# Pacing of the first indirect row fetches in the typed layer and the relation layer with filler work on GpSimd

A Trainium2 kernel in raw Bass, reviewed for correctness before it was run.

## The reference

~~~python
import numpy as np
import jax
import jax.numpy as jnp
def _softmax(x, axis=-1):
    return jax.nn.softmax(x, axis=axis)
def _gelu(x):
    return jax.nn.gelu(x, approximate=True)
def _silu(x):
    return jax.nn.silu(x)
def _sigmoid(x):
    return jax.nn.sigmoid(x)
def _layernorm(x, axis=-1, eps=1e-05):
    m = jnp.mean(x, axis=axis, keepdims=True)
    v = jnp.var(x, axis=axis, keepdims=True)
    return (x - m) / jnp.sqrt(v + eps)
def _scatter_add(tgt, idx, src, axis=0):
    return tgt.at[idx].add(src)
def _segment_sum(src, seg, n):
    return jax.ops.segment_sum(src, seg, n)
kernel_name = 'mk_gnn_preln_d4_gnn_r16_87b0ba'
def setup_inputs(seed: int=0):
    np.random.seed(seed)
    _w = jnp.asarray
    def _rec_inputs():
        import jax
        import jax.numpy as jnp
        _gk = jax.random.key(seed)
        x = 0.0001712 + 1 * jax.random.normal(jax.random.fold_in(_gk, 1), (6250, 16), jnp.float32)
        _s = jax.random.randint(jax.random.fold_in(_gk, 2), (100000,), 0, 6250, jnp.int32)
        _d = jax.random.randint(jax.random.fold_in(_gk, 3), (100000,), 0, 6250, jnp.int32)
        _loop = jnp.arange(6250, dtype=jnp.int32)
        src = jnp.concatenate([_s, _d, _loop])
        dst = jnp.concatenate([_d, _s, _loop])
        _o = jnp.argsort(dst, stable=True)
        src = src[_o]
        dst = dst[_o]
        edge_attr_16 = -0.00010739 + 0.99994 * jax.random.normal(jax.random.fold_in(_gk, 12), (206250, 16), jnp.float32)
        edge_type_8 = jax.random.randint(jax.random.fold_in(_gk, 14), (206250,), 0, 8, jnp.int32)
        edge_type_90 = jax.random.randint(jax.random.fold_in(_gk, 15), (206250,), 0, 90, jnp.int32)
        return (x, src, dst, edge_attr_16, edge_type_8, edge_type_90)
    x, src, dst, edge_attr_16, edge_type_8, edge_type_90 = _rec_inputs()
    def _L0_gnn_setup():
        import jax, jax.numpy as jnp
        import numpy as np
        N = 3125
        E = 25000
        IN_CH = 16
        SLOPE = 0.01
        def leaky(v):
            return jnp.where(v > 0, v, SLOPE * v)
        def gcn_conv(x, src, dst, W, b, n):
            h = x @ W
            deg = jnp.zeros((n,), x.dtype).at[dst].add(1.0) + 1.0
            dinv = jax.lax.rsqrt(deg)
            norm = dinv[src] * dinv[dst]
            agg = jax.ops.segment_sum(h[src] * norm[:, None], dst, num_segments=n)
            agg = agg + h * (dinv * dinv)[:, None]
            return agg + b
        key = jax.random.key(seed)
        ks = jax.random.split(key, 24)
        def w(k, i, o):
            return jax.random.normal(k, (i, o), jnp.float32) / np.sqrt(i)
        inp = {'x': jax.random.normal(ks[0], (N, IN_CH), jnp.float32), 'edge_index': jax.random.randint(ks[1], (2, E), 0, N, jnp.int64), 'enc_W0': w(ks[2], IN_CH, 64), 'enc_b0': jnp.zeros((64,), jnp.float32), 'enc_W1': w(ks[3], 64, 128), 'enc_b1': jnp.zeros((128,), jnp.float32), 'enc_W2': w(ks[4], 128, 64), 'enc_b2': jnp.zeros((64,), jnp.float32), 'lat_W0': w(ks[5], 64, 32), 'lat_b0': jnp.zeros((32,), jnp.float32), 'lat_W1': w(ks[6], 32, 3), 'lat_b1': jnp.zeros((3,), jnp.float32), 'dfc_W0': w(ks[7], 3, 32), 'dfc_b0': jnp.zeros((32,), jnp.float32), 'dfc_W1': w(ks[8], 32, 64), 'dfc_b1': jnp.zeros((64,), jnp.float32), 'dec_W0': w(ks[9], 64, 128), 'dec_b0': jnp.zeros((128,), jnp.float32), 'dec_W1': w(ks[10], 128, 64), 'dec_b1': jnp.zeros((64,), jnp.float32), 'dec_W2': w(ks[11], 64, IN_CH), 'dec_b2': jnp.zeros((IN_CH,), jnp.float32)}
        return inp
    _L0_gnn_all = _L0_gnn_setup()
    _L0_gnn_in = {k: v for k, v in _L0_gnn_all.items() if k in ('enc_W0', 'enc_b0', 'enc_W1', 'enc_b1', 'enc_W2', 'enc_b2', 'lat_W0', 'lat_b0', 'lat_W1', 'lat_b1', 'dfc_W0', 'dfc_b0', 'dfc_W1', 'dfc_b1', 'dec_W0', 'dec_b0', 'dec_W1', 'dec_b1', 'dec_W2', 'dec_b2')}
    del _L0_gnn_all
    def _L1_gnn_setup():
        import jax, jax.numpy as jnp
        import numpy as np
        N_NODES = 6250
        N_EDGES = 62500
        MSG_DIM = 16
        HID_DIM = 16
        N_EDGE_TYPE = 8
        key = jax.random.key(seed)
        ks = jax.random.split(key, 9)
        features = jax.random.normal(ks[0], (N_NODES, HID_DIM), dtype=jnp.float32)
        edge_src = jax.random.randint(ks[1], (N_EDGES,), 0, N_NODES, dtype=jnp.int32)
        edge_dst = jax.random.randint(ks[2], (N_EDGES,), 0, N_NODES, dtype=jnp.int32)
        edge_type = jax.random.randint(ks[3], (N_EDGES,), 0, N_EDGE_TYPE, dtype=jnp.int32)
        edge_emb = jax.random.normal(ks[4], (N_EDGE_TYPE, MSG_DIM * HID_DIM), dtype=jnp.float32) * 0.1
        s = 1.0 / np.sqrt(HID_DIM)
        w_ih = jax.random.uniform(ks[5], (3 * HID_DIM, MSG_DIM), minval=-s, maxval=s, dtype=jnp.float32)
        w_hh = jax.random.uniform(ks[6], (3 * HID_DIM, HID_DIM), minval=-s, maxval=s, dtype=jnp.float32)
        b_ih = jax.random.uniform(ks[7], (3 * HID_DIM,), minval=-s, maxval=s, dtype=jnp.float32)
        b_hh = jax.random.uniform(ks[8], (3 * HID_DIM,), minval=-s, maxval=s, dtype=jnp.float32)
        return {'features': features, 'edge_src': edge_src, 'edge_dst': edge_dst, 'edge_type': edge_type, 'edge_emb': edge_emb, 'w_ih': w_ih, 'w_hh': w_hh, 'b_ih': b_ih, 'b_hh': b_hh}
    _L1_gnn_all = _L1_gnn_setup()
    _L1_gnn_in = {k: v for k, v in _L1_gnn_all.items() if k in ('edge_emb', 'w_ih', 'w_hh', 'b_ih', 'b_hh')}
    del _L1_gnn_all
    def _L2_gnn_setup():
        import jax, jax.numpy as jnp
        import numpy as np
        N_NODES = 62500
        key = jax.random.key(seed)
        k1, k2, k3 = jax.random.split(key, 3)
        x = jax.random.normal(k1, (N_NODES, 16), dtype=jnp.float32)
        edge_index = jax.random.randint(k2, (2, 250000), 0, N_NODES, dtype=jnp.int64)
        W = jax.random.normal(k3, (16, 16), dtype=jnp.float32) * (1.0 / np.sqrt(16.0))
        b = jnp.zeros((16,), dtype=jnp.float32)
        return {'x': x, 'edge_index': edge_index, 'W': W, 'b': b}
    _L2_gnn_all = _L2_gnn_setup()
    _L2_gnn_in = {k: v for k, v in _L2_gnn_all.items() if k in ('W', 'b')}
    del _L2_gnn_all
    def _L3_gnn_setup():
        import jax, jax.numpy as jnp
        import numpy as np
        N, E, IN, OUT, R, B = (3125, 50000, 16, 16, 90, 30)
        key = jax.random.key(seed)
        ks = jax.random.split(key, 9)
        h = jax.random.normal(ks[0], (N, IN), dtype=jnp.float32)
        he = jax.random.normal(ks[1], (E, IN), dtype=jnp.float32)
        Ws = jax.random.normal(ks[2], (OUT, IN), dtype=jnp.float32) * 0.1
        Wa = jax.random.normal(ks[3], (1, 3 * OUT), dtype=jnp.float32) * 0.1
        weight = jax.random.normal(ks[4], (B, IN, OUT), dtype=jnp.float32) * 0.1
        w_comp = jax.random.normal(ks[5], (R, B), dtype=jnp.float32) * 0.1
        src = jax.random.randint(ks[6], (E,), 0, N)
        dst = jax.random.randint(ks[7], (E,), 0, N)
        rel_type = jax.random.randint(ks[8], (E,), 0, R)
        return {'h': h, 'he': he, 'Ws': Ws, 'Wa': Wa, 'weight': weight, 'w_comp': w_comp, 'src': src, 'dst': dst, 'rel_type': rel_type}
    _L3_gnn_all = _L3_gnn_setup()
    _L3_gnn_in = {k: v for k, v in _L3_gnn_all.items() if k in ('Ws', 'Wa', 'weight', 'w_comp')}
    del _L3_gnn_all
    return {'x': x, 'src': src, 'dst': dst, 'edge_attr_16': edge_attr_16, 'edge_type_8': edge_type_8, 'edge_type_90': edge_type_90, 'L0_gnn_enc_W0': _L0_gnn_in['enc_W0'], 'L0_gnn_enc_b0': _L0_gnn_in['enc_b0'], 'L0_gnn_enc_W1': _L0_gnn_in['enc_W1'], 'L0_gnn_enc_b1': _L0_gnn_in['enc_b1'], 'L0_gnn_enc_W2': _L0_gnn_in['enc_W2'], 'L0_gnn_enc_b2': _L0_gnn_in['enc_b2'], 'L0_gnn_lat_W0': _L0_gnn_in['lat_W0'], 'L0_gnn_lat_b0': _L0_gnn_in['lat_b0'], 'L0_gnn_lat_W1': _L0_gnn_in['lat_W1'], 'L0_gnn_lat_b1': _L0_gnn_in['lat_b1'], 'L0_gnn_dfc_W0': _L0_gnn_in['dfc_W0'], 'L0_gnn_dfc_b0': _L0_gnn_in['dfc_b0'], 'L0_gnn_dfc_W1': _L0_gnn_in['dfc_W1'], 'L0_gnn_dfc_b1': _L0_gnn_in['dfc_b1'], 'L0_gnn_dec_W0': _L0_gnn_in['dec_W0'], 'L0_gnn_dec_b0': _L0_gnn_in['dec_b0'], 'L0_gnn_dec_W1': _L0_gnn_in['dec_W1'], 'L0_gnn_dec_b1': _L0_gnn_in['dec_b1'], 'L0_gnn_dec_W2': _L0_gnn_in['dec_W2'], 'L0_gnn_dec_b2': _L0_gnn_in['dec_b2'], 'L1_gnn_edge_emb': _L1_gnn_in['edge_emb'], 'L1_gnn_w_ih': _L1_gnn_in['w_ih'], 'L1_gnn_w_hh': _L1_gnn_in['w_hh'], 'L1_gnn_b_ih': _L1_gnn_in['b_ih'], 'L1_gnn_b_hh': _L1_gnn_in['b_hh'], 'L2_gnn_W': _L2_gnn_in['W'], 'L2_gnn_b': _L2_gnn_in['b'], 'L3_gnn_Ws': _L3_gnn_in['Ws'], 'L3_gnn_Wa': _L3_gnn_in['Wa'], 'L3_gnn_weight': _L3_gnn_in['weight'], 'L3_gnn_w_comp': _L3_gnn_in['w_comp']}
def reference(x, src, dst, edge_attr_16, edge_type_8, edge_type_90, L0_gnn_enc_W0, L0_gnn_enc_b0, L0_gnn_enc_W1, L0_gnn_enc_b1, L0_gnn_enc_W2, L0_gnn_enc_b2, L0_gnn_lat_W0, L0_gnn_lat_b0, L0_gnn_lat_W1, L0_gnn_lat_b1, L0_gnn_dfc_W0, L0_gnn_dfc_b0, L0_gnn_dfc_W1, L0_gnn_dfc_b1, L0_gnn_dec_W0, L0_gnn_dec_b0, L0_gnn_dec_W1, L0_gnn_dec_b1, L0_gnn_dec_W2, L0_gnn_dec_b2, L1_gnn_edge_emb, L1_gnn_w_ih, L1_gnn_w_hh, L1_gnn_b_ih, L1_gnn_b_hh, L2_gnn_W, L2_gnn_b, L3_gnn_Ws, L3_gnn_Wa, L3_gnn_weight, L3_gnn_w_comp):
    import jax
    import jax.numpy as jnp
    def _L0_gnn_ref(x, edge_index, enc_W0, enc_b0, enc_W1, enc_b1, enc_W2, enc_b2, lat_W0, lat_b0, lat_W1, lat_b1, dfc_W0, dfc_b0, dfc_W1, dfc_b1, dec_W0, dec_b0, dec_W1, dec_b1, dec_W2, dec_b2):
        import jax, jax.numpy as jnp
        import numpy as np
        N = 3125
        E = 25000
        IN_CH = 16
        SLOPE = 0.01
        def leaky(v):
            return jnp.where(v > 0, v, SLOPE * v)
        def gcn_conv(x, src, dst, W, b, n):
            h = x @ W
            deg = jnp.zeros((n,), x.dtype).at[dst].add(1.0) + 1.0
            dinv = jax.lax.rsqrt(deg)
            norm = dinv[src] * dinv[dst]
            agg = jax.ops.segment_sum(h[src] * norm[:, None], dst, num_segments=n)
            agg = agg + h * (dinv * dinv)[:, None]
            return agg + b
        src, dst = (edge_index[0], edge_index[1])
        n = x.shape[0]
        h = leaky(gcn_conv(x, src, dst, enc_W0, enc_b0, n))
        h = leaky(gcn_conv(h, src, dst, enc_W1, enc_b1, n))
        h = leaky(gcn_conv(h, src, dst, enc_W2, enc_b2, n))
        h = leaky(h @ lat_W0 + lat_b0)
        h = h @ lat_W1 + lat_b1
        h = leaky(h @ dfc_W0 + dfc_b0)
        h = leaky(h @ dfc_W1 + dfc_b1)
        h = leaky(gcn_conv(h, src, dst, dec_W0, dec_b0, n))
        h = leaky(gcn_conv(h, src, dst, dec_W1, dec_b1, n))
        h = leaky(gcn_conv(h, src, dst, dec_W2, dec_b2, n))
        return jnp.tanh(h)
    def _L1_gnn_ref(features, edge_src, edge_dst, edge_type, edge_emb, w_ih, w_hh, b_ih, b_hh):
        import jax, jax.numpy as jnp
        import numpy as np
        N_NODES = 6250
        N_EDGES = 62500
        MSG_DIM = 16
        HID_DIM = 16
        N_EDGE_TYPE = 8
        n_nodes = features.shape[0]
        A = edge_emb[edge_type].reshape(-1, MSG_DIM, HID_DIM)
        h_src = features[edge_src]
        msg = jnp.einsum('emh,eh->em', A, h_src)
        m = jax.ops.segment_sum(msg, edge_dst, num_segments=n_nodes)
        gi = m @ w_ih.T + b_ih
        gh = features @ w_hh.T + b_hh
        i_r, i_z, i_n = jnp.split(gi, 3, axis=-1)
        h_r, h_z, h_n = jnp.split(gh, 3, axis=-1)
        r = jax.nn.sigmoid(i_r + h_r)
        z = jax.nn.sigmoid(i_z + h_z)
        n = jnp.tanh(i_n + r * h_n)
        h_new = (1.0 - z) * n + z * features
        return h_new
    def _L2_gnn_ref(x, edge_index, W, b):
        import jax, jax.numpy as jnp
        import numpy as np
        N_NODES = 62500
        n = x.shape[0]
        row, col = (edge_index[0], edge_index[1])
        h = x @ W
        deg = jax.ops.segment_sum(jnp.ones_like(col, dtype=h.dtype), col, num_segments=n) + 1.0
        dinv = jax.lax.rsqrt(deg)
        norm = dinv[row] * dinv[col]
        msgs = h[row] * norm[:, None]
        agg = jax.ops.segment_sum(msgs, col, num_segments=n)
        out = agg + h * (dinv * dinv)[:, None] + b
        return out
    def _L3_gnn_ref(h, he, Ws, Wa, weight, w_comp, src, dst, rel_type):
        import jax, jax.numpy as jnp
        import numpy as np
        N, E, IN, OUT, R, B = (3125, 50000, 16, 16, 90, 30)
        n_nodes, in_dim = h.shape
        num_bases, _, out_dim = weight.shape
        num_rels = w_comp.shape[0]
        V = weight.reshape(in_dim, num_bases, out_dim)
        W_rel = jnp.matmul(w_comp, V).reshape(num_rels, in_dim, out_dim)
        h_src = h[src]
        z_src = h_src @ Ws.T
        z_dst = h[dst] @ Ws.T
        z_e = he @ Ws.T
        e = jnp.concatenate([z_src, z_e, z_dst], axis=1) @ Wa.T
        msg = jnp.einsum('ei,eio->eo', h_src, W_rel[rel_type]) * e
        h_out = jax.ops.segment_sum(msg, dst, num_segments=n_nodes)
        return h_out
    edge_index = jnp.stack([src, dst])
    h = jnp.maximum(_layernorm(x, axis=-1), 0.0)
    x = x + _L0_gnn_ref(h, edge_index, L0_gnn_enc_W0, L0_gnn_enc_b0, L0_gnn_enc_W1, L0_gnn_enc_b1, L0_gnn_enc_W2, L0_gnn_enc_b2, L0_gnn_lat_W0, L0_gnn_lat_b0, L0_gnn_lat_W1, L0_gnn_lat_b1, L0_gnn_dfc_W0, L0_gnn_dfc_b0, L0_gnn_dfc_W1, L0_gnn_dfc_b1, L0_gnn_dec_W0, L0_gnn_dec_b0, L0_gnn_dec_W1, L0_gnn_dec_b1, L0_gnn_dec_W2, L0_gnn_dec_b2)
    h = jnp.maximum(_layernorm(x, axis=-1), 0.0)
    x = x + _L1_gnn_ref(h, src, dst, edge_type_8, L1_gnn_edge_emb, L1_gnn_w_ih, L1_gnn_w_hh, L1_gnn_b_ih, L1_gnn_b_hh)
    h = jnp.maximum(_layernorm(x, axis=-1), 0.0)
    x = x + _L2_gnn_ref(h, edge_index, L2_gnn_W, L2_gnn_b)
    h = jnp.maximum(_layernorm(x, axis=-1), 0.0)
    x = x + _L3_gnn_ref(h, edge_attr_16, L3_gnn_Ws, L3_gnn_Wa, L3_gnn_weight, L3_gnn_w_comp, src, dst, edge_type_90)
    return x
_drawn_inputs = setup_inputs
def setup_inputs(seed=0):
    import zlib
    import numpy as np
    out = dict(_drawn_inputs(seed))
    spreads = {'L0_gnn_enc_b0': (0.0, 0.8),
     'L0_gnn_enc_b1': (0.0, 0.8),
     'L0_gnn_enc_b2': (0.0, 2.0),
     'L0_gnn_lat_b0': (0.0, 2.0),
     'L0_gnn_lat_b1': (0.0, 1.204),
     'L0_gnn_dfc_b0': (0.0, 1.157),
     'L0_gnn_dfc_b1': (0.0, 1.253),
     'L0_gnn_dec_b0': (0.0, 0.8),
     'L0_gnn_dec_b1': (0.0, 0.282),
     'L0_gnn_dec_b2': (0.0, 0.8),
     'L2_gnn_b': (0.0, 0.1)}
    factors = {'L0_gnn_enc_W0': 3.242,
     'L0_gnn_enc_W1': 5.829,
     'L0_gnn_lat_W0': 3.206,
     'L1_gnn_b_hh': 2.74}
    for name, (base, spread) in spreads.items():
        noise = np.random.default_rng([zlib.crc32(name.encode()), seed]).standard_normal(out[name].shape)
        drawn = base * np.exp(spread * noise) if base else spread * noise
        out[name] = jnp.asarray(drawn.astype(out[name].dtype))
    for name, factor in factors.items():
        out[name] = (out[name] * factor).astype(out[name].dtype)
    return out
~~~

## The kernel before

This version passed the check below.

Parts that the change does not touch are left out, as marked.

~~~python
import concourse.bass as bass
from concourse import mybir
from contextlib import ExitStack
F32, BF16, F16, I32, U32 = mybir.dt.float32, mybir.dt.bfloat16, mybir.dt.float16, mybir.dt.int32, mybir.dt.uint32
FP8, U8 = mybir.dt.float8e4, mybir.dt.uint8
ALU = mybir.AluOpType
ACT = mybir.ActivationFunctionType
AX = mybir.AxisListType
P = 128
N, E, F = 6250, 206250, 16
NT = -(-N // P)
NP = NT * P
SUP = 8
BODY = 2 * SUP
ITS = -(-E // (P * BODY))
ET = ITS * BODY
EP = ET * P
SG = ET // SUP
SE = SUP * P
MROWS = NP + 2 * 64
R8, R90 = 8, 90
CH = 448
NCH = NP // CH
RING = 4
TG = 7
EPS = 1e-5
SLOPE = 0.01
WIN = 64
GD = 16
NG = NP // GD
GC = CH // GD
WINDOWS = ((0, 6), (2, 11), (5, 15), (8, 16), (12, 16))
KT = len(WINDOWS)
SLOTS = KT * P
SUB = 32
NSUB = -(-EP // (SUB * P))
COLS = NT * GD
CW = NT * max(b - a for a, b in WINDOWS)
HD = GD // 2
BG = 4
QG = 2
QT = QG * KT
NB = NG // BG
BC = GC // BG
UNIT = 16.0
TOP = 14
TINY, HUGE = 2.0 ** -100, 2.0 ** 100
H_TOP = 4.0
NEVER = -1.0e6
KK = 8
STACKS = -(-NT // KK)
GROUPS = NT // TG
HALVES = 2
HE = SE // HALVES
GJ = -(-NP // (KK * P))
LASTK = NP // KK - (GJ - 1) * P
ROWS6 = LASTK + KK
QR = P // 4
HSCALE = 2.0 ** 11
FAR = -32768.0
RC = F + 1
XW = 7 * F
XC = R90 * RC
LEAD1, DIRECT1, ROWS_AHEAD = 3, 80, 12
PLAIN, LEAD, DIRECT = 11, 2, 96
SPLIT_FROM = 4
FIRST_TILES = 12
BEYOND = 1 << 20
STEP = 8.0
HIT = 2.0 ** -6
NEAR = 1 / 8.25 ** 2
class Counted:
    def __init__(self, nc, name):
        self.sem = nc.alloc_semaphore(name)
# ... lines 75 to 79 left out
class Looped:
    def __init__(self, nc, name, per=1, step=1):
        self.sem, self.per, self.step, self.n0 = nc.alloc_semaphore(name), per, step, 0
# ... lines 83 to 96 left out
def program(nc, t, wcols, out):
    pe, dve, act, pool, sp = nc.tensor, nc.vector, nc.scalar, nc.gpsimd, nc.sync
    engines = [pe.engine, dve.engine, act.engine, pool.engine, sp.engine]
    life = ExitStack()
    turns = nc.alloc_semaphore("turns")
    def hold(eng, sem, value):
        eng.wait_ge(sem, value)
        eng.sem_inc(turns, 1)
    done = {e: Counted(nc, f"done_{n}") for e, n in ((pe, "pe"), (dve, "dve"), (act, "act"), (pool, "pool"))}
    s_load = Counted(nc, "loaded")
    def step(eng, ins):
        return done[eng].by(ins)
    def link(eng, ins):
        tok = step(eng, ins)
        need(eng, tok)
        return tok
    def sb(stack, name, shape, dt=F32):
        return stack.enter_context(nc.sbuf_tensor(name, list(shape), dt))
    def banks(stack, name, n):
        return [stack.enter_context(nc.psum_tensor(f"{name}{b}", [P, 512], F32)) for b in range(n)]
    adj = nc.dram_tensor("adj", (NCH, P, NT * CH), FP8).ap()
    rec_dram = nc.dram_tensor("edge_records", (EP + SLOTS, 2), F32).ap()
    h_dram = nc.dram_tensor("h_rows", (NP, F), F32).ap()
    keys_dram = nc.dram_tensor("src_div8_mod8_rows", (2, EP), F16).ap()
    key2_dram, key1_dram = keys_dram[0:1, :], keys_dram[1:2, :]
    last_dram = nc.dram_tensor("last_keys", (2 * SG, 4, HE), F16).ap()
    i1_dram = nc.dram_tensor("typed_rows_8", (P, ET), I32).ap()
    t1_dram = nc.dram_tensor("typed_table_8", (NP * R8, F), F32).ap()
    i3_dram = nc.dram_tensor("typed_rows_90", (P, ET), I32).ap()
    t3_dram = nc.dram_tensor("typed_table_90", (NP * R90, RC), F32).ap()
    type3_dram = nc.dram_tensor("type_90_row", (1, EP), F16).ap()
    term_dram = nc.dram_tensor("edge_terms", (P, ET), F32).ap()
    u_dram = nc.dram_tensor("u_row", (1, 3 * F), F32).ap()
    m1_dram = nc.dram_tensor("m1_rows", (MROWS, 2, 2 * F), F32).ap()
    m3_dram = nc.dram_tensor("m3_rows", (MROWS, 2, 2 * F), F32).ap()
    v_dram = {c: nc.dram_tensor(f"v_rows{c}", (NP, c), F32).ap() for c in (F, 64)}
    s_dram = {c: nc.dram_tensor(f"s_rows{c}", (MROWS, c), F32).ap() for c in (F, 64)}
    rel_dram = nc.dram_tensor("rel_flat", (F, R90, F), F32).ap()
    X = sb(life, "X", [P, NT, F])
    W = sb(life, "W", [P, t["wpack"].shape[1]])
    I128 = sb(life, "I128", [P, P])
    dloc = sb(life, "dloc", [P, ET])
    baseI = sb(life, "baseI", [P, SG], I32)
    dinvN = sb(life, "dinvN", [P, NT])
    iotaP = sb(life, "iotaP", [P, 1])
    iotaPi = sb(life, "iotaPi", [P, 1], I32)
    iota128 = sb(life, "iota128", [P, P])
    H = sb(life, "H", [P, NT, F])
    q1 = sb(life, "q1", [P, NT, F])
    mean = sb(life, "mean", [P, NT])
    var = sb(life, "var", [P, NT])
    rel = sb(life, "rel", [R90, 3, 256], BF16)
    t_u = sb(life, "t_u", [P, 3 * F])
    path = sb(life, "path", [P, 1], I32)
    onerow = sb(life, "onerow", [1, P])
    bad = sb(life, "bad", [P, 4])
    allones = sb(life, "allones", [P, P])
    build_or_wx = sb(life, "build_or_wx", [P, NG + CW // 2 + P + 1])
    goff = build_or_wx[0:1, 0:NG].bitcast(I32)
    iotaC = build_or_wx[:, NG:NG + CW // 2].bitcast(F16)
    spread = build_or_wx[:, NG + CW // 2:NG + CW // 2 + P]
    ones16 = sb(life, "ones16", [P, 32], F16)
    diag = sb(life, "diag", [P, P // 2], FP8)
    latent_w = sb(life, "latent_w", [32, 32])[:, :]
    latent_b = sb(life, "latent_b", [32, 1])[:, :]
    growth = sb(life, "growth", [1, 10])
    def w(name):
        if not isinstance(name, str):
            return name
        r, c0, c1 = wcols[name]
        return W[0:r, c0:c1]
    def over(ap, n):
        return ap.rearrange("p (a o) -> p a o", o=1).to_broadcast([ap.shape[0], ap.shape[1], n])
    def under(ap, n):
        return ap.rearrange("p (o a) -> p o a", o=1).to_broadcast([ap.shape[0], n, ap.shape[1]])
    def spread_of(tiles):
        h, q = H[:, tiles, :], q1[:, tiles, :]
        link(dve, dve.tensor_reduce(mean[:, tiles], X[:, tiles, :], AX.X, ALU.add))
        link(dve, dve.scalar_tensor_tensor(h, over(mean[:, tiles], F), -1.0 / F, X[:, tiles, :], ALU.mult, ALU.add))
        link(dve, dve.tensor_tensor(q, h, h, ALU.mult))
        return link(dve, dve.tensor_reduce(var[:, tiles], q, AX.X, ALU.add))
    def norm_of_spread(tok):
        need(dve, tok)
        need(act, link(dve, dve.tensor_scalar(var[:, :], var[:, :], 1.0 / F, EPS, ALU.mult, ALU.add)))
        need(dve, step(act, act.activation(var[:, :], var[:, :], ACT.Sqrt)))
        link(dve, dve.reciprocal(var[:, :], var[:, :]))
        return link(dve, dve.scalar_tensor_tensor(H[:, :, :], H[:, :, :], 0.0, over(var[:, :], F), ALU.max, ALU.mult))
    def norm(x_tok):
        need(dve, x_tok)
        link(dve, dve.tensor_reduce(mean[:, :], X[:, :, :], AX.X, ALU.add))
        link(dve, dve.tensor_scalar(mean[:, :], mean[:, :], 1.0 / F, None, ALU.mult))
        link(dve, dve.tensor_tensor(H[:, :, :], X[:, :, :], over(mean[:, :], F), ALU.subtract))
        link(dve, dve.tensor_tensor(q1[:, :, :], H[:, :, :], H[:, :, :], ALU.mult))
        link(dve, dve.tensor_reduce(var[:, :], q1[:, :, :], AX.X, ALU.add))
        need(act, link(dve, dve.tensor_scalar(var[:, :], var[:, :], 1.0 / F, EPS, ALU.mult, ALU.add)))
        need(dve, step(act, act.activation(var[:, :], var[:, :], ACT.Sqrt)))
        link(dve, dve.reciprocal(var[:, :], var[:, :]))
        return link(dve, dve.scalar_tensor_tensor(H[:, :, :], H[:, :, :], 0.0, over(var[:, :], F), ALU.max, ALU.mult))
    ring = [sb(life, f"ring{r}", [P, NT, CH], FP8) for r in range(RING)]
    dinvB = sb(life, "dinvB", [P, NP])
    build = ExitStack()
    RB, OB, CB = 4, 4, 3
    recs_in = [sb(build, f"recs{i}", [P, BG, KT, 2]) for i in range(RB)]
    lo16 = [sb(build, f"lo16_{i}", [P, BG * KT], F16) for i in range(2)]
    iotaQ = sb(build, "iotaQ", [P, P, QT], F16)
    C0, C4 = (NT * (WINDOWS[j][1] - WINDOWS[j][0]) for j in (0, KT - 1))
    colsF = sb(build, "colsF", [P, C0])
    firstof = sb(build, "firstof", [P, BG, KT])
    offset = [sb(build, f"offset{i}", [P, BG, KT]) for i in range(2)]
    keys4 = [sb(build, f"keys4_{i}", [P, C4], FP8) for i in range(OB)]
    keys0 = [sb(build, f"keys0_{i}", [P, C0], FP8) for i in range(OB // 2)]
    lows = [sb(build, f"lows{i}", [P, P, QT], F16) for i in range(3)]
    keys = [sb(build, f"keys{i}", [P, KT - 1, CW], F16) for i in range(OB)]
    part_deg = sb(build, "part_deg", [P, 2 * CH])
    zf = sb(build, "zf", [P, ET])
    deg_sum = sb(build, "deg_sum", [P, 1])
    third = sb(build, "third", [P, 2 * CH // P])
    desk = [sb(build, f"desk{i}", [P, ET], I32) for i in range(2)]
    c0, c1 = wcols["enc0"][1], wcols["dfc1"][2]
    b0, b1 = wcols["enc_b1"][1], wcols["dec_b1"][2]
    absW = sb(build, "absW", [P, c1 - c0])
    absB = sb(build, "absB", [P, b1 - b0])
    absL = sb(build, "absL", [32, 33])
    vecs = sb(build, "vecs", [P, 7, 2])
    q1_words = q1[:, :, :].rearrange("p t f -> p (t f)")
    junk, dlast = q1_words[:, 0:SG], q1_words[0:1, SG:2 * SG].bitcast(I32)
# ... lines 223 to 225 left out
    cells = [build.enter_context(nc.psum_tensor(f"cells{i}", [P, 2, 512], F32)) for i in range(CB)]
    degs = build.enter_context(nc.psum_tensor("degs", [P, 512], F32))
    degN = degs[:, CH:CH + NT]
    spreadN = build.enter_context(nc.psum_tensor("spreadN", [P, 512], F32))
    s_in_rec = [nc.alloc_semaphore(f"rec_in{i}") for i in range(RB)]
    s_hot = nc.alloc_semaphore("onehots_made")
    s_act_hot = nc.alloc_semaphore("act_onehots_made")
    s_offset = nc.alloc_semaphore("offsets_made")
    s_lo = nc.alloc_semaphore("lows_cast")
    s_cell = nc.alloc_semaphore("cells_counted")
    s_evict = nc.alloc_semaphore("cells_kept")
    s_diag = nc.alloc_semaphore("diagonal_added")
    s_kept = [nc.alloc_semaphore(f"chunk_stored{r}") for r in range(RING)]
    s_part = nc.alloc_semaphore("degree_parts")
    s_partc = nc.alloc_semaphore("degree_parts_copied")
    s_deg = nc.alloc_semaphore("degrees_summed")
    s_root = nc.alloc_semaphore("degree_roots")
    s_dinv = nc.alloc_semaphore("dinv_made")
    s_wide = nc.alloc_semaphore("dinv_spread")
    s_widec = nc.alloc_semaphore("dinv_spread_kept")
    s_ask, s_limit, s_limitc = (nc.alloc_semaphore(f"limits_{x}") for x in ("asked", "multiplied", "copied"))
    s_checked = nc.alloc_semaphore("edges_checked")
    s_var, s_varc = nc.alloc_semaphore("variances"), nc.alloc_semaphore("variance_roots")
# ... lines 249 to 307 left out
    FIRST_BELOW = 24
# ... lines 309 to 363 left out
    LIMITS, CHECK, SORTED = (16, 28, 40), 4, 80
    size = lambda name, rows: absW[0:rows, wcols[name][1] - c0:wcols[name][2] - c0]
    bias = lambda name: absB[0:wcols[name][0], wcols[name][1] - b0:wcols[name][1] - b0 + 1]
    ENDS = (("enc2", P, 3, 64), ("dfc1", 32, 6, 64), ("dec1", P, 4, 64), ("dec2", 64, 2, F))
# ... lines 368 to 444 left out
    DEG_MM, DEG_COPY, DEG_SUM, DEG_ROOT, DEG_INV, DEG_WIDE = 15, 17, 19, 20, 25, (26, 32)
    ROOT = ACT.Abs_reciprocal_sqrt
    PT = 2 * CH // P
    WIDE = ((0, 4), (4, PT))
# ... lines 449 to 468 left out
    def make_onehots():
        for g in range(NG):
# ... lines 471 to 486 left out
            for j, (a, b) in enumerate(WINDOWS[:KT - 1]):
                if j == 0 and g % 3 == 2:
                    continue
                C = (b - a) * NT
# ... lines 491 to 512 left out
    FIRST, LAST = ([f(j for j, (a, b) in enumerate(WINDOWS) if a < (h + 1) * HD and b > h * HD) for h in range(2)] for f in (min, max))
# ... lines 514 to 582 left out
    AHEAD = 2
# ... lines 584 to 717 left out
    def gru_step(tag, sums, c, h_turned, reload):
        gru = ExitStack()
        C = sums.shape[1]
        pair = sb(gru, tag + "gru_pair", [P, NT, C])
        M = sb(gru, tag + "gru_m", [P, NT, F])
        MT = sb(gru, tag + "gru_MT", [P, STACKS, P])
        gates = sb(gru, tag + "gru_gates", [P, NT, 2 * F])
        new = pair[:, :, 2 * F:3 * F] if C == 4 * F else sb(gru, tag + "gru_new", [P, NT, F])[:, :, :]
        made = gru.enter_context(nc.psum_tensor(tag + "gru_made", [P, STACKS, 512], F32))
# ... lines 727 to 768 left out
    def finish(tag, l3, sums, counts):
        C = sums.shape[1]
        both = sb(l3, f"{tag}M", [P, NT, C])
        M = [both[:, :, i * 2 * F:(i + 1) * 2 * F] for i in range(C // (2 * F))]
# ... lines 773 to 790 left out
    def general_degrees():
# ... lines 792 to 799 left out
        hist = s.enter_context(nc.psum_tensor("gen_hist", [P, 512], F32))
# ... lines 801 to 828 left out
    def layers_general(h_tok):
        tag = "g_"
        def dense_scope(name):
            s = ExitStack()
            return dict(
                Y=sb(s, f"{name}_Y", [P, NP]),
# ... lines 835 to 965 left out
        def split_matrix(T, r, src):
# ... lines 967 to 969 left out
            link(dve, dve.tensor_tensor(T[:, 2, :], r, T[:, 1, :], ALU.subtract))
        emb = sb(life, "emb", [R8, 3, 256], BF16)
        matrices = ExitStack()
        relO, relT = (sb(matrices, f"gen_rel{x}", [R90, 256]) for x in "OT")
# ... lines 974 to 999 left out
        def table_from_Y(d, name, Fi, Fo, toks, layer=None, leaky=False):
            ps = d["ps"]
            ready = [] if layer else list(toks)
            PER = 2
# ... lines 1004 to 1094 left out
    def layers_fast(h_tok):
# ... lines 1096 to 1104 left out
        s_used = nc.alloc_semaphore("chunk_used")
        s_chunk = [nc.alloc_semaphore(f"chunk_in{r}") for r in range(RING + 2)]
# ... lines 1107 to 1124 left out
        def dense_scope(name, tables=2, Fo=64):
            s = ExitStack()
            ps = banks(s, f"{name}_ps", 8)
            return dict(
                T=[sb(s, f"{name}_T{i}", [P, NT, 2 * Fo], F16) for i in range(tables)],
# ... lines 1130 to 1135 left out
                Y=[sb(s, f"{name}_Y{i}", [P, 2 * CH]) for i in range(4)],
# ... lines 1137 to 1337 left out
        def edge_terms(s):
            BT = 8
# ... lines 1340 to 1459 left out
        def typed_layer(x_spread, HT):
            s = ExitStack()
            kinds = ["table" if k >= LEAD1 and (k - LEAD1 + 1) * DIRECT1 // (SG - LEAD1) > (k - LEAD1) * DIRECT1 // (SG - LEAD1) else "matmul" for k in range(SG)]
            PK = [k for k in range(SG) if kinds[k] == "matmul"]
            GK = [k for k in range(SG) if kinds[k] == "table"]
            n = len(PK)
            after = [[g for g, k in enumerate(GK) if PK[i] < k and (i + 1 == n or k < PK[i + 1])] for i in range(n)]
            RG = 8
# ... lines 1468 to 1482 left out
            G = [sb(s, f"G{b}", [P, SUP, 2, F], F16) for b in range(2)]
            tyh = [sb(s, f"tyh{b}", [P, SUP, R8], F16) for b in range(2)]
            dsth = [sb(s, f"dsth{b}", [P, SUP, WIN], F16) for b in range(2)]
            dstw = [sb(s, f"dstw{b}", [P, SUP, WIN]) for b in range(3)]
            rows = [sb(s, f"rows{b}", [P, SUP, F]) for b in range(RG)]
            byt = [behind[:, 0:WIN], sb(s, "byt1", [P, WIN])[:, :]]
            sums = [behind[:, WIN + h * F:WIN + (h + 1) * F] for h in range(3)] + [sb(s, "sums3", [P, F])[:, :]]
            whole = [sb(s, f"whole{h}", [P, 2 * F]) for h in range(4)]
            iota8 = sb(s, "iota8", [P, R8], I32)
            Y = HT[:, :, :].rearrange("p b c -> p (b c)")
# ... lines 1493 to 1505 left out
            for x in whole:
                blank = step(pool, pool.memset(x[:, F:2 * F], 0.0))
            act.wait_ge(*blank)
            assert len(stage) == -(-NT // 4)
            iota_ready = step(pool, pool.iota(iota8[:, :], pattern=[[1, R8]], base=0, channel_multiplier=0))
            def turn_rows(h_tok):
                pe.wait_ge(*h_tok)
                for b in range(STACKS):
                    m = min(KK, NT - b * KK)
                    ins = pe.transpose(ps_g[b // 4][0:m * F, b % 4 * P:(b % 4 + 1) * P], H[:, b * KK:b * KK + m, :].rearrange("p t f -> p (t f)"), I128[:, :])
                    if b == 3:
                        dve.wait_ge(*c_t.by(ins))
                        first = c_tabd.by(dve.tensor_copy(Y[:, 0:4 * P], ps_g[0][:, :]))
                tok = c_t.by(ins)
                act.wait_ge(*tok)
                act.activation(Y[:, 4 * P:(STACKS - 1) * P], ps_g[1][:, 0:(STACKS - 5) * P], ACT.Copy)
                return first, c_tab.by(act.activation(Y[0:m * F, (STACKS - 1) * P:STACKS * P], ps_g[1][0:m * F, (STACKS - 5) * P:(STACKS - 4) * P], ACT.Copy))
            def make_table(turned):
                four = [ps_f, ps_t, ps_m, ps_a]
                kept = []
                pe.wait_ge(*turned[0])
                pe.wait_ge(*blocks_ready)
                for i, b in enumerate(range(0, NT, 4)):
                    m = min(4, NT - b)
                    if i >= 4:
                        pe.wait_ge(*kept[i - 4])
                    if b == 4 * KK:
                        pe.wait_ge(*turned[1])
                    k0 = b % KK * F
                    tok = c_t.by(pe.matmul(four[i % 4][:, 0:m * P], Y[k0:k0 + m * F, b // KK * P:(b // KK + 1) * P],
                                           blocks[k0:k0 + m * F, b % KK * P:(b % KK + m) * P], start=True, stop=True, tile_position=(k0, 0)))
                    to, fro = stage[i][:, 0:m, :], four[i % 4][:, 0:m * P].rearrange("p (t c) -> p t c", c=P)
                    if i % 2:
                        act.wait_ge(*tok)
                        kept.append(c_tab.by(act.activation(to, fro, ACT.Copy)))
                    else:
                        dve.wait_ge(*tok)
                        kept.append(c_tabd.by(dve.tensor_copy(to, fro)))
                    sp.wait_ge(*kept[-1])
                    s_tab.by(sp.dma_start(t1_dram[b * P * R8:(b + m) * P * R8, :].rearrange("(t p k) o -> p t (k o)", p=P, k=R8), to), 16)
                return kept, tok
            def load_keys(i):
                b = i % 3
                if i >= 3:
                    sp.wait_ge(*hot_tok[i - 3])
                e = slice(PK[i] * SE, (PK[i] + 1) * SE)
                k_in[b].by(sp.dma_start(krow[b][:, :], key2_dram[:, e].to_broadcast([P, SE])), 16)
                rows8 = last_dram[2 * PK[i]:2 * PK[i] + 2].rearrange("h r e -> (h r) e").rearrange("r (q e) -> r q e", q=1)
                keys_tok[i] = k_in[b].by(sp.dma_start(klast[b][:, :], rows8.to_broadcast([8, LASTK, HE])), 16)
            def fetch_rows(g):
                b, k = g % RG, GK[g]
                if g == 0:
                    pool.wait_ge(*index_ready)
                    pool.wait_ge(s_tab.sem, s_tab.n)
                if g >= RG:
                    pool.wait_ge(*a_tok[g - RG])
                for j in range(SUP):
                    r_tok_[g] = r_in[b].by(pool.indirect_dma_start(
                        rows[b][:, j, :], None, t1_dram, bass.IndirectOffsetOnAxis(ap=idxA[:, k * SUP + j:k * SUP + j + 1], axis=0)), 16)
            def make_hot(i):
                b = i % 2
                dve.wait_ge(*keys_tok[i])
                if i >= 2:
                    dve.wait_ge(*gat[i - 2, HALVES - 1])
                for j in range(GJ - 1):
                    dve.tensor_scalar(hot[b][:, j, :], krow[i % 3][:, :], w("at_key")[:, j:j + 1], None, ALU.is_equal)
                hot_tok[i] = c_hot.by(dve.tensor_scalar(hot[b][:, GJ - 1, 0:HE], klast[i % 3][:, :], w("at_key")[:, GJ - 1:GJ], None, ALU.is_equal))
            def gather(i):
                b = i % 2
                pe.wait_ge(*hot_tok[i])
                if i:
                    pe.wait_ge(*selt[i - 1, HALVES - 1])
                for g in range(2 * HALVES):
                    at = slice(QR * g, QR * g + ROWS6)
                    pe.matmul(ps_g[g][:, 0:HE], last[at, :], hot[b][at, GJ - 1, 0:HE], start=True, stop=False, tile_position=(QR * g, 0))
                for h in range(HALVES):
                    for p in range(2):
                        for j in range(GJ - 1):
                            ins = pe.matmul(ps_g[2 * h + p][:, 0:HE], parts[p][:, j, :], hot[b][:, j, h * HE:(h + 1) * HE], start=False, stop=j == GJ - 2)
                    gat[i, h] = c_gat.by(ins)
                    if i and h == 0:
                        fold_tok[i - 1] = gat[i, h]
                        keep_rows(i - 1)
                    act.wait_ge(*gat[i, h])
                    for p in range(2):
                        selt[i, h] = c_sel.by(act.activation(sel[b][2 * h + p][:, :], ps_g[2 * h + p][:, 0:HE], ACT.Relu))
            def fold_rows(i):
                pe.wait_ge(*selt[i, HALVES - 1])
                if i:
                    pe.wait_ge(*G_tok[i - 1])
                for j in range(SUP):
                    h, q = j // (SUP // HALVES), j % (SUP // HALVES)
                    for p in range(2):
                        c = (2 * j + p) * F
                        ins = pe.matmul(ps_f[:, c:c + F], sel[i % 2][2 * h + p][:, q * P:(q + 1) * P], fold[:, :], start=True, stop=True)
                if i + 1 == n:
                    fold_tok[i] = c_fold.by(ins)
            def keep_rows(i):
                act.wait_ge(*fold_tok[i])
                if i >= 2:
                    act.wait_ge(*typed_tok[i - 2])
                G_tok[i] = c_G.by(act.activation(G[i % 2][:, :, :, :], ps_f[:, 0:2 * P].rearrange("p (e z f) -> p e z f", z=2, f=F), ACT.Copy))
            def make_typed(i):
                b, k = i % 2, PK[i]
                if i >= 2:
                    dve.wait_ge(*typed_tok[i - 2])
                    dve.wait_ge(*byt_tok[i - 2])
                dve.tensor_tensor(dsth[b][:, :, :], under(iota128[:, 0:WIN], SUP), over(dloc[:, k * SUP:(k + 1) * SUP], WIN), ALU.is_equal)
                dve.wait_ge(*c_typed.by(dve.tensor_tensor(tyh[b][:, :, :], under(iota8[:, :], SUP), over(t8A[:, k * SUP:(k + 1) * SUP], R8), ALU.is_equal)))
                dve.wait_ge(*G_tok[i])
                for p in range(2):
                    gp = G[b][:, :, p, :].rearrange("p e (o f) -> p e o f", o=1).to_broadcast([P, SUP, R8, F])
                    ty = tyh[b][:, :, :].rearrange("p e (r o) -> p e r o", o=1).to_broadcast([P, SUP, R8, F])
                    typed_tok[i] = c_typed.by(dve.tensor_tensor(typed[b][:, p, :, :, :], gp, ty, ALU.mult))
            def sum_types(i):
                b = i % 2
                if i == n:
                    sum_rows_behind(n - 1)
                    message(n - 1)
# ... lines 1625 to 1664 left out
            def row_sums(g):
# ... lines 1666 to 1669 left out
                for j in range(SUP):
                    z = j % 2 * WIN
                    ins = pe.matmul(ps_a[z:z + WIN, 0:F], dstw[g % 3][:, j, :], rows[g % RG][:, j, :], start=j < 2, stop=j >= SUP - 2, tile_position=(0, z))
                return ins
            def keep_sums(k, ready, turn=0):
# ... lines 1675 to 1783 left out
        def relation_layer(x_spread, terms, wx, w_ready):
            s = ExitStack()
            flat = [ring[r][:, :, :].rearrange("p k d -> p (k d)") for r in range(RING)]
            HOT = GJ * SE
# ... lines 1788 to 1795 left out
            ST = len(stage)
# ... lines 1797 to 1802 left out
            EK = [k for k in range(SG) if kinds[k] != "table"]
            GK = [k for k in range(SG) if kinds[k] == "table"]
# ... lines 1805 to 1807 left out
            RG, RT, MC = 6, 12, 2 * F + 1
# ... lines 1809 to 1816 left out
            G = [sb(s, f"l3_G{b}", [P, SUP, F]) for b in range(2)]
# ... lines 1818 to 1820 left out
            msg = [sb(s, f"l3_msg{b}", [P, SUP, 2 * F]) for b in range(3)]
            rows = [sb(s, f"l3_rows{b}", [P, SUP, MC + 1]) for b in range(RG)]
            W34 = SUP * (MC + 1)
            table_rows = [flat[3].bitcast(F32)[:, b * W34:(b + 1) * W34].rearrange("p (e c) -> p e c", e=SUP) for b in range(RT - RG)]
            table_rows += [x[:, :, :] for x in rows]
            sums = [sb(s, f"l3_sums{h}", [P, 2 * F]) for h in range(2)]
# ... lines 1827 to 1859 left out
                    bank = bank3[i % 3][:, :].bitcast(BF16)
                    if i >= 3:
                        pe.wait_ge(*kept[i - 3])
                    for m in range(TG):
                        ins = pe.transpose(bank[0:XW, m * P:(m + 1) * P], Hx[:, b + m, :], I16[:, :])
                    act.wait_ge(*c_xt.by(ins))
                    kept.append(c_xkept.by(act.activation(HxT[:, b * P:(b + TG) * P], bank[0:XW, 0:TG * P], ACT.Copy)))
                pe.wait_ge(*kept[-1])
                pe.wait_ge(*w_ready)
            def table_tile(m):
                bank3 = [ps_g[0], ps_g[1], ps_f]
                for j in range(3):
                    c = slice(j * XC // 3, (j + 1) * XC // 3)
                    if m:
                        pe.wait_ge(*tab_tok[m - 1, j])
                    tok = c_t.by(pe.matmul(bank3[j][:, 0:XC // 3], HxT[:, m * P:(m + 1) * P], wx[:, c], start=True, stop=True))
                    if m < FIRST_TILES and j == 1:
                        dve.wait_ge(*tok)
                        if m >= ST:
                            dve.wait_ge(*stored_tok[m - ST])
                        tab_tok[m, j] = c_x.by(dve.tensor_copy(stage[m % ST][:, c], bank3[j][:, 0:XC // 3]))
                    else:
                        act.wait_ge(*tok)
                        if m >= ST and j == 0:
                            act.wait_ge(*stored_tok[m - ST])
                        tab_tok[m, j] = c_tab.by(act.activation(stage[m % ST][:, c], bank3[j][:, 0:XC // 3], ACT.Copy))
                for j in range(1, 3):
                    sp.wait_ge(*tab_tok[m, j])
                stored_tok[m] = s_tab[m % ST].by(sp.dma_start(t3_dram[m * P * R90:(m + 1) * P * R90, :].rearrange("(p r) c -> p (r c)", p=P), stage[m % ST]), 16)
            def load_edges(i):
                b, k = i % 2, EK[i]
                if i >= 2:
                    sp.wait_ge(*ty_tok[i - 2])
                e = slice(k * SE, (k + 1) * SE)
                keys_tok[i] = k_in[b].by(sp.dma_start(trow[b][:, :], type3_dram[:, e].to_broadcast([R90, SE])), 16)
                if by_matmul[i]:
                    k_in[b].by(sp.dma_start(krow[b][:, :], key2_dram[:, e].to_broadcast([P, SE])), 16)
                    k_in[b].by(sp.dma_start(klast[b][0:LASTK, :], key2_dram[:, e].to_broadcast([LASTK, SE])), 16)
                    keys_tok[i] = k_in[b].by(sp.dma_start(klast[b][LASTK:ROWS6, :], key1_dram[:, e].to_broadcast([KK, SE])), 16)
            def fetch_plain_rows(r):
                b = r % RG
                if r >= RG:
                    pool.wait_ge(*slot_free[r - RG])
                for j in range(SUP):
                    r_tok_[r] = r_in[RT - RG + b].by(pool.indirect_dma_start(
                        rows[b][:, j, 0:F], None, h_dram, bass.IndirectOffsetOnAxis(ap=srcA[:, r * SUP + j:r * SUP + j + 1], axis=0)), 16)
            def fetch_table_rows(g):
                b, k = g % RT, GK[g]
                if g == 0:
                    pool.wait_ge(*index_ready)
                    for m in range(NT - ST, NT):
                        pool.wait_ge(*stored_tok[m])
                if g >= RT:
                    pool.wait_ge(*a_tok[GK[g - RT]])
                elif g >= RT - RG:
                    pool.wait_ge(*slot_free[max(r for r in range(PLAIN) if r % RG == g - (RT - RG))])
                for j in range(SUP):
                    rt_tok[g] = r_in[b].by(pool.indirect_dma_start(
                        table_rows[b][:, j, 0:RC], None, t3_dram, bass.IndirectOffsetOnAxis(ap=idxA[:, k * SUP + j:k * SUP + j + 1], axis=0)), 16)
            def make_hot(i):
                b = i % 2
                dve.wait_ge(*keys_tok[i])
                if by_matmul[i]:
                    if i >= 2 and by_matmul[i - 2]:
                        dve.wait_ge(*gat[i - 2, HALVES - 1])
                    else:
                        for m in range(NT - ST, NT):
                            if m % ST >= 3:
                                dve.wait_ge(*stored_tok[m])
                        dve.wait_ge(*c_x.by(dve.memset(hot[b][:, GJ - 1, :], 0.0)))
                    for j in range(GJ - 1):
                        dve.tensor_scalar(hot[b][:, j, :], krow[b][:, :], w("at_key")[:, j:j + 1], None, ALU.is_equal)
                    hot_tok[i] = c_hot.by(dve.tensor_scalar(
                        hot[b][0:ROWS6, GJ - 1, :], klast[b][:, :], w("at_key")[0:ROWS6, GJ - 1:GJ], None, ALU.is_equal))
                if i >= 3:
                    dve.wait_ge(*w_tok[i - 3, SUP // 2 - 1])
                ty_tok[i] = c_ty.by(dve.tensor_scalar(tyh[i % 3][:, :], trow[b][:, :], iotaP[0:R90, :], None, ALU.is_equal))
            def make_dst(tile, k, tok):
                if tok:
                    dve.wait_ge(*tok)
                return c_dst.by(dve.tensor_tensor(tile, under(iota128[:, 0:WIN], SUP), over(dloc[:, k * SUP:(k + 1) * SUP], WIN), ALU.is_equal))
            def gather(i, h):
                b = i % 2
                pe.wait_ge(*hot_tok[i])
                for p in range(2):
                    if (p, "sel") in selt:
                        pe.wait_ge(*selt[p, "sel"])
                    for j in range(GJ):
                        ins = pe.matmul(ps_g[p][:, 0:HE], parts[p][:, j, :], hot[b][:, j, h * HE:(h + 1) * HE],
                                        start=j == 0, stop=j == GJ - 1)
                    gat[i, h] = c_gat.by(ins)
                    act.wait_ge(*gat[i, h])
                    if p == 0 and i >= 2 and by_matmul[i - 2]:
                        act.wait_ge(*fold_tok[i - 2])
                    selt[p, "sel"] = selt[i, h] = c_sel.by(act.activation(sel[b][2 * h + p][:, :], ps_g[p][:, 0:HE], ACT.Relu))
            def fold_rows(i):
                pe.wait_ge(*selt[i, HALVES - 1])
                if i and by_matmul[i - 1]:
                    pe.wait_ge(*G_tok[i - 1])
                for j in range(SUP):
                    h, q = j // (SUP // HALVES), j % (SUP // HALVES)
                    for p in range(2):
                        ins = pe.matmul(ps_f[:, j * F:(j + 1) * F], sel[i % 2][2 * h + p][:, q * P:(q + 1) * P], fold[:, :], start=p == 0, stop=p == 1)
                fold_tok[i] = c_fold.by(ins)
            def keep_rows(i):
                act.wait_ge(*fold_tok[i])
                if i >= 2:
                    act.wait_ge(*prod_tok[i - 2, SUP // 2 - 1])
                    act.wait_ge(*e_tok[i - 2])
                G_tok[i] = c_G.by(act.activation(G[i % 2][:, :, :], ps_f[:, 0:SUP * F].rearrange("p (e c) -> p e c", c=F), ACT.Copy, scale=1.0 / HSCALE))
            def expand(i, between=()):
                pe.wait_ge(*ty_tok[i])
                for q in range(SUP // 2):
                    if q == SUP // 4:
                        for m in between:
                            table_tile(m)
                    if i:
                        pe.wait_ge(*prod_tok[i - 1, q])
                    for j in (2 * q, 2 * q + 1):
# ... lines 1979 to 1982 left out
            def messages(i):
# ... lines 1984 to 1986 left out
                else:
                    rows_of, tok = rows[i % RG][:, :, 0:F], r_tok_[i]
                dve.wait_ge(*tok)
                dve.wait_ge(*c_e.by(dve.tensor_tensor(ua[b][:, :, :], rows_of, under(t_u[:, 0:F], SUP), ALU.mult)))
# ... lines 1991 to 2015 left out
            def weigh_rows(g):
                rows, k = table_rows[g % RT], GK[g]
                dve.wait_ge(*rt_tok[g])
                dve.wait_ge(*c_e.by(dve.tensor_tensor(eG[g % 2][:, :], rows[:, :, F], termA[:, k * SUP:(k + 1) * SUP], ALU.add)))
# ... lines 2020 to 2028 left out
            def put_sums(k):
# ... lines 2030 to 2035 left out
                C = F if kinds[k] != "table" else RC
# ... lines 2037 to 2040 left out
            TILES = [0] + [FIRST_TILES + 4 * i for i in range(PLAIN - 1)] + [NT]
# ... lines 2042 to 2051 left out
            for i in range(n + 2):
# ... lines 2053 to 2086 left out
                if i >= 2:
# ... lines 2088 to 2090 left out
                    for g in after[i - 2]:
                        k = GK[g]
                        add_up(k, dstG[g % 4], table_rows[g % RT], MC, rows_tok[g], dstg_tok[g])
                        put_sums(k)
            need(sp, *[(x.sem, x.n) for x in o_out])
# ... lines 2096 to 2125 left out
    for sem in unused_by_general:
        nc.release_semaphore(sem)
    for c, n in before:
        c.n = n
    with nc.Else():
        layers_general(h_tok)
    life.close()
def layout(inputs):
    import numpy as np
# ... lines 2135 to 2174 left out
    d["gru_rows"] = np.stack([np.tile(np.concatenate([bi, zero]), KK), np.tile(np.concatenate([bh[0:2 * F], zero, bh[2 * F:]]), KK)])
    ws = {
# ... lines 2177 to 2180 left out
        "gcn": np.concatenate([a["L2_gnn_W"]] * 2), "gcn_b_row": np.tile(a["L2_gnn_b"], 512 // F)[None], "dec_b2_row": np.tile(g("dec_b2"), 512 // F)[None], "emb": a["L1_gnn_edge_emb"],
# ... lines 2182 to 2184 left out
    A = a["L1_gnn_edge_emb"].reshape(R8, F, F)
# ... lines 2186 to 2192 left out
    ws["enc0_row"] = np.tile(g("enc_b0"), TG)[None]
    ws["dfc1_w"] = g("dfc_W1")
    ws["dfc1_row"] = np.tile(g("dfc_b1"), TG)[None]
# ... lines 2196 to 2209 left out
def kernel(**inputs):
# ... lines 2211 to 2214 left out
    t = {k: nc.dram_tensor(f"in_{k}", v.shape, mybir.dt.from_np(v.dtype), kind="ExternalInput").ap() for k, v in arrays.items()}
    out = nc.dram_tensor("out_x", (P, NT * F), F32, kind="ExternalOutput").ap()
# ... lines 2217 to 2220 left out
~~~

## The change

In both edge layers, the first row fetches have no earlier consumer to wait for, so GpSimd issues their indirect DMAs as fast as it can. The change spaces them out by putting a small GpSimd memset of a scratch tile, `pause`, after each indirect DMA. It does this only while the row ring is first being filled (`g < RG`, `g < RT`). Later groups are already paced by their waits on consumers, and no data that the layers use is touched.

~~~diff
--- before.py
+++ after.py
@@ -159,8 +159,9 @@
     diag = sb(life, "diag", [P, P // 2], FP8)
     latent_w = sb(life, "latent_w", [32, 32])[:, :]
     latent_b = sb(life, "latent_b", [32, 1])[:, :]
     growth = sb(life, "growth", [1, 10])
+    pause = sb(life, "pause", [P, 128])
     def w(name):
         if not isinstance(name, str):
             return name
         r, c0, c1 = wcols[name]
@@ -1561,8 +1562,10 @@
                     pool.wait_ge(*a_tok[g - RG])
                 for j in range(SUP):
                     r_tok_[g] = r_in[b].by(pool.indirect_dma_start(
                         rows[b][:, j, :], None, t1_dram, bass.IndirectOffsetOnAxis(ap=idxA[:, k * SUP + j:k * SUP + j + 1], axis=0)), 16)
+                    if g < RG:
+                        pool.memset(pause[:, :], 0.0)
             def make_hot(i):
                 b = i % 2
                 dve.wait_ge(*keys_tok[i])
                 if i >= 2:
@@ -1915,8 +1918,10 @@
                     pool.wait_ge(*slot_free[max(r for r in range(PLAIN) if r % RG == g - (RT - RG))])
                 for j in range(SUP):
                     rt_tok[g] = r_in[b].by(pool.indirect_dma_start(
                         table_rows[b][:, j, 0:RC], None, t3_dram, bass.IndirectOffsetOnAxis(ap=idxA[:, k * SUP + j:k * SUP + j + 1], axis=0)), 16)
+                    if g < RT:
+                        pool.memset(pause[:, :], 0.0)
             def make_hot(i):
                 b = i % 2
                 dve.wait_ge(*keys_tok[i])
                 if by_matmul[i]:
~~~

## The check

The check is the build for the chip, then a run in the instruction-level simulator with its race detector on. The run must end, and the outputs must be finite and agree with the reference within bounds. The ways it can end:

A. it passes
B. a data race: two accesses to the same memory (SBUF, PSUM or DRAM) that nothing orders, a PSUM bank conflict among them
C. a semaphore race: a wait that different increments can meet, or an increment or clear that is not ordered with a wait and can change what the wait sees
D. deadlock or hang: instructions wait on each other for ever, whether the build finds the cycle, the simulator stops, or the run times out
E. NaN or inf turns up in an output or on the way
F. wrong values: finite, but they differ from the reference by more than the check allows
G. a read of memory that was never written or still holds another tile's data, or an access out of bounds
H. the build refuses the kernel: no space, an operand or instruction that the hardware rules do not allow, or a check of the builder such as low-precision accumulation
I. the chip stops the program with an error

## The review, before the run

**What is new.** There is one life-long SBUF tensor, `pause = sb(life, "pause", [P, 128])`, and a `pool.memset(pause[:, :], 0.0)` after each indirect DMA of the first groups. With `RG = 8` and `SUP = 8` that makes 64 memsets in the typed layer. With `RT = 12` it makes 96 in the relation layer. No value that reaches the output depends on them.

**Ordering on `pause` (least trusted).** GpSimd is the only writer and nothing reads the tensor, so the only hazard is write after write. Every memset covers the same 128 partitions and the same 512 bytes, carries no increment, and is followed by no wait on its completion.

- In `fetch_rows` the waits are `index_ready` and `s_tab` at `g == 0`, then `a_tok[g - RG]` only from `g >= RG`. Groups 0 to 7 therefore issue 64 overlapping writes with no wait after the first group's.
- In `fetch_table_rows`, groups 0 to 5 have no wait after the first group's. Groups 6 to 11 wait on `slot_free`, which tracks consumption of plain rows and not any memset. Inside a group the eight memsets are always unordered.
- The indirect DMA between two memsets increments `r_in[b]`, and GpSimd does not wait on it there. Issuing a DMA is not a completion wait for the memset before it.

On the silicon this looks harmless. Each Q7 core serves its own 16 partitions, takes its instructions in order and writes the same zeros. The Trainium skill's GPSIMD reference does state that consecutive Pool instructions are no barrier between cores and that ordering comes from a completion semaphore. Whether the detector forgives same-engine overwrites is the open point.

The existing code suggests caution. The relation layer's `make_hot` overwrites part of a DVE memset from DVE itself, and it guards that with `dve.wait_ge(*c_x.by(dve.memset(hot[b][:, GJ - 1, :], 0.0)))`. `make_typed` also makes DVE wait on its own `typed_tok[i - 2]` before it rewrites `tyh[b]`. The unguarded same-address writes visible elsewhere are PE accumulations in PSUM, which are a special case. `link(pool, ...)` exists and is not used here, so no line orders these memsets.

**SBUF space.** `pause` costs 512 bytes per partition in every phase.
- The ring takes 4 × 49 × 448 = 87,808 bytes and `dinvB` takes 25,088.
- The other visible life tensors take about 24 KB, and `W` adds perhaps 12 to 16 KB.
- The build scope adds roughly 54 KB.
- That comes to about 203 to 207 KB against about 212,800 usable bytes. The layer scopes also reuse ring memory heavily.

It probably fits, but the hidden parts could leave less than 512 bytes.

**Semaphores.** No increment or wait is added, so the counts in `r_in`, `a_tok`, `slot_free` and `rt_tok` are unchanged. Every old wait still meets the same values.

**Deadlock.** A memset waits for nothing. GpSimd reaches its later waits somewhat later and in the same order, so no new cycle forms.

**Row buffers.** The destinations `rows[b][:, j, :]` and `table_rows[b][:, j, 0:RC]` keep their tokens. `pause` is a separate allocation and overlaps neither.

**Operand rules.** A GpSimd memset of float32 in SBUF is legal. The kernel already does it for `whole` with `pool.memset(x[:, F:2 * F], 0.0)`. PSUM is not touched.

**Uninitialised reads and numerics.** `pause` is never read, and the added writes are finite zeros. The reference comparison cannot change.

**The general path.** `layers_general` does not use `pause`; it only loses the same 512 bytes.

Values, counts and shapes are closed. What remains open is 160 unsynchronised writes to one address range, in a kernel that otherwise takes care to order such pairs.

A 0.37, B 0.46, C 0.01, D 0.01, E 0.005, F 0.01, G 0.01, H 0.12, I 0.005

Forecast: B

## The result

The version failed with a data race.

~~~text
RaceCondition: Single-core race (core 0)
WRITE(pause) without proper synchronization with prior op WRITE(pause) which is Pool instruction #349, but this WRITE is only synchronized with Pool instructions through #341.
Prior Instruction I-20773 :  PL Memset out=[dt.float32@pause_set:[[128, 128], [1, 128]]] mode=Const constant=0 
Current Instruction I-20777 :  PL Memset out=[dt.float32@pause_set:[[128, 128], [1, 128]]] mode=Const constant=0 
~~~

## The repair

A later version passed the same check. Against the failing version:

~~~diff
--- before.py
+++ after.py
@@ -1558,19 +1558,19 @@
                 if g == 0:
                     pool.wait_ge(*index_ready)
                     pool.wait_ge(s_tab.sem, s_tab.n)
                 if g >= RG:
                     pool.wait_ge(*a_tok[g - RG])
                 for j in range(SUP):
                     r_tok_[g] = r_in[b].by(pool.indirect_dma_start(
                         rows[b][:, j, :], None, t1_dram, bass.IndirectOffsetOnAxis(ap=idxA[:, k * SUP + j:k * SUP + j + 1], axis=0)), 16)
                     if g < RG:
-                        pool.memset(pause[:, :], 0.0)
+                        link(pool, pool.memset(pause[:, :], 0.0))
             def make_hot(i):
                 b = i % 2
                 dve.wait_ge(*keys_tok[i])
                 if i >= 2:
                     dve.wait_ge(*gat[i - 2, HALVES - 1])
                 for j in range(GJ - 1):
                     dve.tensor_scalar(hot[b][:, j, :], krow[i % 3][:, :], w("at_key")[:, j:j + 1], None, ALU.is_equal)
                 hot_tok[i] = c_hot.by(dve.tensor_scalar(hot[b][:, GJ - 1, 0:HE], klast[i % 3][:, :], w("at_key")[:, GJ - 1:GJ], None, ALU.is_equal))
             def gather(i):
@@ -1914,19 +1914,19 @@
                         pool.wait_ge(*stored_tok[m])
                 if g >= RT:
                     pool.wait_ge(*a_tok[GK[g - RT]])
                 elif g >= RT - RG:
                     pool.wait_ge(*slot_free[max(r for r in range(PLAIN) if r % RG == g - (RT - RG))])
                 for j in range(SUP):
                     rt_tok[g] = r_in[b].by(pool.indirect_dma_start(
                         table_rows[b][:, j, 0:RC], None, t3_dram, bass.IndirectOffsetOnAxis(ap=idxA[:, k * SUP + j:k * SUP + j + 1], axis=0)), 16)
                     if g < RT:
-                        pool.memset(pause[:, :], 0.0)
+                        link(pool, pool.memset(pause[:, :], 0.0))
             def make_hot(i):
                 b = i % 2
                 dve.wait_ge(*keys_tok[i])
                 if by_matmul[i]:
                     if i >= 2 and by_matmul[i - 2]:
                         dve.wait_ge(*gat[i - 2, HALVES - 1])
                     else:
                         for m in range(NT - ST, NT):
                             if m % ST >= 3:
~~~

## Which parts matter

Each of these was run through the same check:

- only the part of the repair at lines 1567 to 1567 (from `pool.memset(pause[:, :], 0.0)`) of the failing version: failed with a data race, as before
- only the part of the repair at lines 1923 to 1923 (from `pool.memset(pause[:, :], 0.0)`) of the failing version: failed with a data race, as before

## Why

**The fault.** The two lines are the same statement in `fetch_rows` and `fetch_table_rows`: `pool.memset(pause[:, :], 0.0)`. Each runs once per trip of `for j in range(SUP)`, on one tensor, over its whole extent of 128 partitions and 128 float32 words. Neither memset carries an increment, and GpSimd waits on the completion of none of them.

**The order of events.** In one trip GpSimd issues an indirect DMA and then a memset of `pause`. The next trip issues another indirect DMA and another memset of the same bytes.

Between these two memsets the code shown gives GpSimd only the DMA. Its increment goes to `r_in[b]`, and GpSimd does not wait on that semaphore there. Even if it did, nothing shown says that the DMA's completion would cover the memset.

The waits that do exist stand outside the `j` loop:
- `index_ready` and `s_tab` at `g == 0`;
- `stored_tok` at `g == 0` in the relation layer;
- `slot_free` from `g >= RT - RG`, which is 12 − 6 = 6;
- `a_tok` only from `g >= RG` or `g >= RT`, where the memset no longer runs.

So within every group eight writes of the same range follow each other unordered. That is 64 writes in the typed layer (8 × 8) and 96 in the relation layer (12 × 8).

**The message.** It names two Pool `Memset` instructions with the identical output pattern on `pause_set`. The earlier one is Pool instruction #349. The later one "is only synchronized with Pool instructions through #341". The last Pool completion that GpSimd had observed, directly or through another engine, was therefore #341, and #349 lay beyond it. Program order between these two Pool memsets was not accepted as an order. This is a write-after-write race on one engine; by the code, no output value depends on it.

**The repair.** Both lines become `link(pool, pool.memset(pause[:, :], 0.0))`. `link` takes a token with `step(eng, ins)`, which attaches an increment of `done[pool]` to the memset, and then calls `need(eng, tok)`. The bodies of `by` and `need` are not shown. Their uses elsewhere are those of an increment on that instruction and of a wait by that engine on that token. GpSimd then passes each memset only when it has completed, so the next memset in either function is ordered behind all earlier ones, across groups and from the typed layer to the relation layer as well.

This is a real ordering and not a suppression of the check, although the ordered writes protect no value that anything reads.

**Which lines matter.** Both do. With only the line at 1567 changed, the version still failed with a data race. With only the line at 1923 changed, it also still failed with a data race. Each site therefore races on its own, and neither fix covers the other. The tensor's allocation, `pause = sb(life, "pause", [P, 128])`, stays in the passing version and has no part in the failure.

**What is not settled.** The printed message does not tell which function or which trip its two instructions belong to, nor what Pool instructions #342 to #348 are. The messages of the two partial runs are not printed, so it is inferred that each comes from the site left unrepaired. Dropping the memsets gives back the earlier version, which passed, apart from the then unused tensor. Giving each memset its own slice of a larger scratch tensor would also remove the overlap, but that was not run.

## On a chip

Probably only the checker objects. Every write stores the same zeros, nothing in the code shown reads `pause`, and by the Trainium skill's "GPSIMD Engine Reference" each Q7 core goes on to the next instruction's share only after its own 16 partitions of the previous one, so the final bytes are the same in any case. This rests on that page and the code; no run on a chip is shown.

## The review in hindsight

The forecast was right. The deciding step was the sentence that every memset covers the same bytes, "carries no increment, and is followed by no wait on its completion", together with the list of waits showing that none falls inside the `j` loop. The remark that "Issuing a DMA is not a completion wait for the memset before it" closed the one escape. The precedent from the relation layer's `make_hot`, where DVE waits for its own memset before it overwrites part of it, was the best evidence that the detector does not take same-engine order for granted.

One supporting example was weaker than presented. In `make_typed`, the wait on `typed_tok[i - 2]` before `tyh[b]` is rewritten orders an earlier read of `tyh[b]` before the write. For `tyh[b]` it is not an instance of two writes to one range, which was the pair in question.

The review named both sites and pointed out the unused `link(pool, ...)`, which is the form the repair took at both.

## What to carry to other kernels

Filler or delay instructions such as a memset still write memory. When a change repeats such a write on one scratch tensor, look for a wait on the previous write's completion, even when both run on the same engine and store the same constant, because here the race detector did not accept program order between two Pool memsets. Do not count a wait on some other instruction in between, such as a DMA, unless that instruction's completion implies the write's. When the same statement is added in two places, repair both: here each one alone was enough to fail.
